# A change to a kernel

A Trainium2 kernel in raw Bass. Each change is traced through the code before it is run; then its result is given, and at the end why.

## The reference

~~~python
import numpy as np
import jax
import jax.numpy as jnp
def _softmax(x, axis=-1):
    return jax.nn.softmax(x, axis=axis)
def _gelu(x):
    return jax.nn.gelu(x, approximate=True)
def _silu(x):
    return jax.nn.silu(x)
def _sigmoid(x):
    return jax.nn.sigmoid(x)
def _layernorm(x, axis=-1, eps=1e-05):
    m = jnp.mean(x, axis=axis, keepdims=True)
    v = jnp.var(x, axis=axis, keepdims=True)
    return (x - m) / jnp.sqrt(v + eps)
def _scatter_add(tgt, idx, src, axis=0):
    return tgt.at[idx].add(src)
def _segment_sum(src, seg, n):
    return jax.ops.segment_sum(src, seg, n)
kernel_name = 'mk_recurrent_d1_jaxref_r4_983f5b'
def setup_inputs(seed: int=0):
    np.random.seed(seed)
    _w = jnp.asarray
    def _L0_attn_setup():
        import jax, jax.numpy as jnp
        import numpy as np
        N_HEADS = 16
        WINDOW = 128
        EPS = 1e-06
        NEG_INF = -1e+30
        def _l2norm(t):
            n = jnp.sqrt(jnp.sum(t * t, axis=-1, keepdims=True))
            return t / jnp.maximum(n, EPS)
        key = jax.random.key(seed)
        ks = jax.random.split(key, 5)
        B, T, D = (2, 512, 256)
        scale = 1.0 / np.sqrt(D)
        return {'x': jax.random.normal(ks[0], (B, T, D), dtype=jnp.float32), 'Wq': jax.random.normal(ks[1], (D, D), dtype=jnp.float32) * scale, 'Wk': jax.random.normal(ks[2], (D, D), dtype=jnp.float32) * scale, 'Wv': jax.random.normal(ks[3], (D, D), dtype=jnp.float32) * scale, 'Wo': jax.random.normal(ks[4], (D, D), dtype=jnp.float32) * scale}
    _L0_attn_in = _L0_attn_setup()
    def _L0_ffn_setup():
        import jax, jax.numpy as jnp
        import numpy as np
        BLOCK = 16
        _GRID = jnp.array([0.0, 0.5, 1.0, 1.5, 2.0, 3.0, 4.0, 6.0], dtype=jnp.float32)
        _MID = jnp.array([0.25, 0.75, 1.25, 1.75, 2.5, 3.5, 5.0], dtype=jnp.float32)
        def fp4_quant_dequant(x):
            shape = x.shape
            xb = x.reshape(shape[:-1] + (shape[-1] // BLOCK, BLOCK))
            scale = jnp.max(jnp.abs(xb), axis=-1, keepdims=True) / 6.0
            scale = jnp.maximum(scale, jnp.float32(1e-12))
            xn = xb / scale
            idx = jnp.searchsorted(_MID, jnp.abs(xn))
            q = _GRID[idx] * jnp.sign(xn) * scale
            return q.reshape(shape)
        def fp4_linear(x, w):
            xq = fp4_quant_dequant(x)
            wq = fp4_quant_dequant(w)
            return jnp.einsum('bsk,nk->bsn', xq, wq)
        key = jax.random.key(seed)
        k1, k2, k3, k4 = jax.random.split(key, 4)
        H, I = (256, 704)
        x = jax.random.normal(k1, (4, 1024, H), dtype=jnp.float32)
        w_gate = jax.random.normal(k2, (I, H), dtype=jnp.float32) * 0.02
        w_up = jax.random.normal(k3, (I, H), dtype=jnp.float32) * 0.02
        w_down = jax.random.normal(k4, (H, I), dtype=jnp.float32) * 0.02
        return {'x': x, 'w_gate': w_gate, 'w_up': w_up, 'w_down': w_down}
    _L0_ffn_in = _L0_ffn_setup()
    _d = {'L0_attn_x': _L0_attn_in['x'], 'L0_attn_Wq': _L0_attn_in['Wq'], 'L0_attn_Wk': _L0_attn_in['Wk'], 'L0_attn_Wv': _L0_attn_in['Wv'], 'L0_attn_Wo': _L0_attn_in['Wo'], 'L0_ffn_w_gate': _L0_ffn_in['w_gate'], 'L0_ffn_w_up': _L0_ffn_in['w_up'], 'L0_ffn_w_down': _L0_ffn_in['w_down']}
    _x0 = _d['L0_attn_x']
    _d['L0_attn_x'] = jax.random.normal(jax.random.fold_in(jax.random.key(seed), 1), (2, 2048, 256), dtype=_x0.dtype)
    del _x0
    return _d
def reference(L0_attn_x, L0_attn_Wq, L0_attn_Wk, L0_attn_Wv, L0_attn_Wo, L0_ffn_w_gate, L0_ffn_w_up, L0_ffn_w_down):
    def _L0_attn_ref(x, Wq, Wk, Wv, Wo):
        import jax, jax.numpy as jnp
        import numpy as np
        N_HEADS = 16
        WINDOW = 128
        EPS = 1e-06
        NEG_INF = -1e+30
        def _l2norm(t):
            n = jnp.sqrt(jnp.sum(t * t, axis=-1, keepdims=True))
            return t / jnp.maximum(n, EPS)
        B, T, D = x.shape
        H, hd = (N_HEADS, D // N_HEADS)
        def proj(W):
            return jnp.einsum('btd,ed->bte', x, W).reshape(B, T, H, hd).transpose(0, 2, 1, 3)
        q = _l2norm(proj(Wq))
        k = _l2norm(proj(Wk))
        v = proj(Wv)
        attn = jnp.einsum('bhqd,bhkd->bhqk', q, k)
        pos = jnp.arange(T)
        rel = pos[None, :] - pos[:, None]
        mask = (rel < 0) | (rel >= WINDOW)
        base = jnp.linspace(0.0, 1.0, H, dtype=x.dtype)
        slopes = jnp.power(jnp.asarray(2.0, x.dtype), -(8.0 * base))
        alibi = -jnp.abs(rel).astype(x.dtype)[None, :, :] * slopes[:, None, None]
        bias = jnp.where(mask[None, :, :], jnp.asarray(NEG_INF, x.dtype), alibi)
        attn = jax.nn.softmax(attn + bias[None], axis=-1)
        out = jnp.einsum('bhqk,bhkd->bhqd', attn, v)
        out = out.transpose(0, 2, 1, 3).reshape(B, T, D)
        return jnp.einsum('btd,ed->bte', out, Wo)
    def _L0_ffn_ref(x, w_gate, w_up, w_down):
        import jax, jax.numpy as jnp
        import numpy as np
        BLOCK = 16
        _GRID = jnp.array([0.0, 0.5, 1.0, 1.5, 2.0, 3.0, 4.0, 6.0], dtype=jnp.float32)
        _MID = jnp.array([0.25, 0.75, 1.25, 1.75, 2.5, 3.5, 5.0], dtype=jnp.float32)
        def fp4_quant_dequant(x):
            shape = x.shape
            xb = x.reshape(shape[:-1] + (shape[-1] // BLOCK, BLOCK))
            scale = jnp.max(jnp.abs(xb), axis=-1, keepdims=True) / 6.0
            scale = jnp.maximum(scale, jnp.float32(1e-12))
            xn = xb / scale
            idx = jnp.searchsorted(_MID, jnp.abs(xn))
            q = _GRID[idx] * jnp.sign(xn) * scale
            return q.reshape(shape)
        def fp4_linear(x, w):
            xq = fp4_quant_dequant(x)
            wq = fp4_quant_dequant(w)
            return jnp.einsum('bsk,nk->bsn', xq, wq)
        gate = fp4_linear(x, w_gate)
        y = fp4_linear(x, w_up)
        h = jax.nn.silu(gate) * y
        return fp4_linear(h, w_down)
    x = L0_attn_x
    xn = _layernorm(x, axis=-1)
    s = _L0_attn_ref(xn, L0_attn_Wq, L0_attn_Wk, L0_attn_Wv, L0_attn_Wo)
    g = _silu(_L0_ffn_ref(xn, L0_ffn_w_gate, L0_ffn_w_up, L0_ffn_w_down))
    x = x + s * g
    return x
_drawn_inputs = setup_inputs
def setup_inputs(seed=0):
    import zlib
    import numpy as np
    out = dict(_drawn_inputs(seed))
    spreads = {}
    factors = {'L0_attn_Wq': 8.0,
     'L0_attn_Wk': 8.0,
     'L0_attn_Wv': 8.0,
     'L0_attn_Wo': 8.0,
     'L0_ffn_w_gate': 8.0,
     'L0_ffn_w_up': 8.0,
     'L0_ffn_w_down': 8.0}
    for name, (base, spread) in spreads.items():
        noise = np.random.default_rng([zlib.crc32(name.encode()), seed]).standard_normal(out[name].shape)
        drawn = base * np.exp(spread * noise) if base else spread * noise
        out[name] = jnp.asarray(drawn.astype(out[name].dtype))
    for name, factor in factors.items():
        out[name] = (out[name] * factor).astype(out[name].dtype)
    return out
~~~

## The kernel

This version passes the check below. Parts that the changes do not touch are left out, as marked.

~~~python
import math
from contextlib import ExitStack
import numpy as np
import concourse.bass as bass
from concourse import mybir
F32, F32R, F16, I32 = mybir.dt.float32, mybir.dt.float32r, mybir.dt.float16, mybir.dt.int32
ALU = mybir.AluOpType
ACT = mybir.ActivationFunctionType
AX = mybir.AxisListType.X
P = 128
BATCH, SEQ, D = 2, 2048, 256
HEADS, HD = 16, 16
FF = 704
QB = 16
TILES = BATCH * SEQ // P
TPB = SEQ // P
KT = D // P
FT = math.ceil(FF / P)
FP = FT * P
HALF = FF // 2
GU_ROWS = 2 * FF // P
LN_EPS, NORM_EPS, SCALE_MIN = 1e-5, 1e-6, 1e-12
STEP_BITS = 0x40800000
MAGIC_A, MAGIC_B = 1.5 * 2**21, 1.5 * 2**22
TIE = 1.0 + 2.0**-22
RSQRT_SEED = 1597463007.0
BIAS_CENTRE = 80
X_GROUP = 4
X_RING = 16
# ... lines 30 to 35 stand in the diff
    with ctx:
        def sb(name, shape, dt=F32):
            return ctx.enter_context(nc.sbuf_tensor(name, shape, dt))
        def sem(name):
            return ctx.enter_context(nc.semaphore(name))
        x_all = sb("x_all", [P, X_RING, D])
        ident = sb("ident", [P, P])
        ident16 = sb("ident16", [P, P], F16)
        wproj = [sb(f"wproj_{p}", [P, KT, 4 * D], F32R) for p in ("hi", "lo")]
# ... lines 45 to 51 stand in the diff
        qk_stack = sb("qk_stack", [P, 2 * HEADS, 4, HD], F16)
        qk_sq = sb("qk_sq", [P, 2 * HEADS, HD])
        qk_raw = sb("qk_raw", [P, 2 * HEADS, HD])
        qk_unit = sb("qk_unit", [P, 2 * HEADS, HD])
        stats = sb("stats", [P, 6])
        moments = [sb(f"moments{i}", [P, 2]) for i in range(3)]
        NS = 2 * HEADS + 1
        ss = sb("ss", [P, NS])
        rsq = [sb(f"rsq{i}", [P, NS]) for i in range(2)]
        newton = sb("newton", [P, NS])
        rstd = sb("rstd", [P, 3])
        xn = [sb(f"xn{i}", [P, D]) for i in range(2)]
        xq = [sb(f"xq{i}", [P, D]) for i in range(2)]
        class Scratch:
            def __init__(self, tag, width):
                self.amax = sb(f"{tag}_amax", [P, width // QB])
                self.scale = sb(f"{tag}_scale", [P, width // QB])
                self.wide = sb(f"{tag}_wide", [P, width // QB])
                self.rscale = sb(f"{tag}_rscale", [P, width // QB])
                self.norm = sb(f"{tag}_norm", [P, width])
                self.magic = sb(f"{tag}_magic", [P, width])
        sx, sh = Scratch("sx", D), Scratch("sh", FF)
        xnT = [[sb(f"xnT{p}{i}", [P, KT, P], F32R) for p in ("hi", "lo")] for i in range(2)]
        xqT = [[sb(f"xqT{p}{i}", [P, KT, P], F32R) for p in ("hi", "lo")] for i in range(2)]
        gate = [sb(f"gate{i}", [P, HALF]) for i in range(2)]
        h_raw = [sb(f"h_raw{i}", [P, FF]) for i in range(2)]
        h_q = [sb(f"h_q{i}", [P, FP]) for i in range(2)]
        hT = [sb(f"hT_{p}", [P, FT, P], F32R) for p in ("hi", "lo")]
        ffn_gate = [sb(f"ffn_gate{i}", [P, D]) for i in range(FG_BUFS)]
        pv_t = sb("pv_t", [P, HEADS // 4, P])
        den = sb("den", [P, HEADS])
# ... lines 83 to 89 stand in the diff
        esem = {e: sem(f"s_{e}") for e in ENG}
        s_load = {n: sem(f"s_load_{n}") for n in
                  ["wproj", "wg", "wu", "wd", "keyfac", "ident", *[f"x{i}" for i in range(X_LOADS)]]}
        s_store = [sem(f"s_store{i}") for i in range(Y_BUFS)]
        at = {("load", n): (s, 16) for n, s in s_load.items()}
        steps = {e: [] for e in [*ENG, "sync"]}
        fresh = {e: [] for e in ENG}
        def step(eng, fn, waits=(), name=None):
            fresh[eng].append((fn, [w for w in waits if w is not None], name))
        held = {e: {} for e in ENG}
        def settle(order={}):
            for eng, queued in fresh.items():
                groups, group = {}, []
                for s in queued:
                    group.append(s)
                    if s[2] is not None:
                        groups[s[2][0]] = groups.get(s[2][0], []) + group
                        if eng not in order:
                            steps[eng] += group
                        group = []
                assert not group
                if eng in order:
                    for label in order[eng].split():
                        if label[0] == "<":
                            steps[eng] += held[eng].pop(label[1:], [])
                            held[eng][label[1:]] = groups.pop(label[1:], [])
                        else:
                            steps[eng] += groups.pop(label, [])
                    assert not groups, (eng, list(groups))
                queued.clear()
        def emit(eng, engine):
            for fn, waits, name in steps[eng]:
# ... lines 122 to 126 left out
        def v(fn, waits=(), name=None): step("dve", fn, waits, name)
        def a(fn, waits=(), name=None): step("act", fn, waits, name)
        def g(fn, waits=(), name=None): step("pool", fn, waits, name)
        def pe(fn, waits=(), name=None): step("pe", fn, waits, name)
        bank_reader = [None] * BANKS
        turn = [0]
        def take(last_reader):
            b = turn[0] % BANKS
            turn[0] += 1
            free, bank_reader[b] = bank_reader[b], last_reader
            return bank[b], free
# ... lines 138 to 141 left out
        def quantise(tag, t, src, dst, s, src_ready, dst_free, mul):
            width = src.shape[1]
            n = width // QB
            amax, scale, wide, rscale = (z[:, 0:n] for z in (s.amax, s.scale, s.wide, s.rscale))
            norm, magic = s.norm[:, 0:width], s.magic[:, 0:width]
            k = lambda w: (f"{w}.{tag}", t)
            v(lambda e: e.tensor_reduce(amax, blocks(src), AX, ALU.max, apply_absolute_value=True),
              [src_ready, s.free], k("amax"))
            v(lambda e: e.tensor_scalar(scale, amax, 1.0 / 6.0, SCALE_MIN, ALU.mult, ALU.max),
              [k("amax")], k("scale"))
            v(lambda e: e.tensor_scalar(wide, scale, TIE, None, ALU.mult), [k("scale")], k("wide"))
            v(lambda e: e.reciprocal(rscale, wide), [k("wide")], k("rscale"))
            step(mul, lambda e: e.tensor_tensor(blocks(norm), blocks(src), per_block(rscale, n), ALU.mult),
                 [k("rscale")], k("norm"))
            v(lambda e: e.tensor_scalar(magic.bitcast(I32), norm.bitcast(I32), STEP_BITS, None,
                                        ALU.bitwise_and), [k("norm")], k("bits"))
            a(lambda e: e.activation(magic, magic, ACT.Copy, bias=MAGIC_B, scale=MAGIC_A),
              [k("bits")], k("magic"))
            step(mul, lambda e: e.tensor_tensor(norm, norm, magic, ALU.add), [k("magic")], k("up"))
            step(mul, lambda e: e.tensor_tensor(norm, norm, magic, ALU.subtract), [k("up")], k("grid"))
            step(mul, lambda e: e.tensor_tensor(blocks(dst), blocks(norm), per_block(scale, n), ALU.mult),
                 [k("grid"), dst_free], k("q"))
            s.free = k("q")
        sx.free = sh.free = None
        def transpose_split(tag, t, srcs, hi, lo, src_ready, dst_free):
            cols = P * len(srcs)
            b, free = take((f"lo.{tag}", t))
            for j, s in enumerate(srcs):
                pe(lambda e, j=j, s=s: e.transpose(b[:, j * P:(j + 1) * P], s, ident[:]),
                   [*src_ready, ("load", "ident"), free] if j == 0 else (),
                   (f"tr.{tag}", t) if j == len(srcs) - 1 else None)
            a(lambda e: e.activation(hi, b[:, 0:cols], ACT.Copy), [(f"tr.{tag}", t), dst_free], (f"hi.{tag}", t))
            v(lambda e: e.tensor_tensor(lo, b[:, 0:cols], hi.bitcast(F32), ALU.subtract),
              [(f"hi.{tag}", t)], (f"lo.{tag}", t))
        def product(out, lhs, rhs, lo, hi, kts, waits, name, free):
            terms = [(0, 0), (0, 1), (1, 0)]
            n = 0
            for kt in range(kts):
                for i, j in terms:
                    first, last = n == 0, n == kts * 3 - 1
                    pe(lambda e, i=i, j=j, kt=kt, first=first, last=last:
                       e.matmul(out, lhs[i][:, kt, :], rhs[j][:, kt, lo:hi], start=first, stop=last),
                       [*waits, free] if first else (), name if last else None)
# ... lines 185 to 235 stand in the diff
        flat = lambda z: z[:].rearrange("p k n -> p (k n)")
        per_head = lambda z, n: z.rearrange("p (h o) -> p h o", o=1).to_broadcast([P, n, HD])
        def ln_stats(t):
            m = moments[t % 3]
            v(lambda e: e.bn_stats(stats[:], x_all[:, t % X_RING, :]),
              [("load", f"x{t // X_GROUP}"), since(t - 1, "moments")], ("stats", t))
            v(lambda e: e.bn_aggr(m[:], stats[:]), [("stats", t)], ("moments", t))
            v(lambda e: e.tensor_scalar(ss[:, 2 * HEADS:NS], m[:, 1:2], LN_EPS, None, ALU.add),
              [("moments", t)], ("var", t))
        def keep_rstd(t, r, ready):
            v(lambda e: e.tensor_copy(rstd[:, t % 3:t % 3 + 1], r), [ready], ("rstd", t))
        def x_norm(t):
            m = moments[t % 3]
            v(lambda e: e.tensor_scalar(xn[t % 2][:], x_all[:, t % X_RING, :], m[:, 0:1],
                                        rstd[:, t % 3:t % 3 + 1], ALU.subtract, ALU.mult),
              [("rstd", t), since(t - 2, "tr.xn")], ("xn", t))
            quantise("x", t, xn[t % 2][:], xq[t % 2][:], sx, ("xn", t), since(t - 2, "tr.xq"), "dve")
        def x_transposes(t):
            transpose_split("xn", t, [xn[t % 2][:, k * P:(k + 1) * P] for k in range(KT)],
                            *map(flat, xnT[t % 2]), [("xn", t)], since(t - 2, "v_mm"))
            transpose_split("xq", t, [xq[t % 2][:, k * P:(k + 1) * P] for k in range(KT)],
                            *map(flat, xqT[t % 2]), [("q.x", t)], since(t - 2, "up_mm1"))
        def projections(t):
# ... lines 259 to 265 stand in the diff
            a(lambda e: e.activation(qk_raw[:], qk, ACT.Copy), [since(t - 1, "unit")], ("qk_raw", t))
            v(lambda e: e.tensor_reduce(ss[:, 0:2 * HEADS], qk_sq[:], AX, ALU.add), [("qk_sq", t)], ("ss_raw", t))
            v(lambda e: e.tensor_scalar(ss[:, 0:2 * HEADS], ss[:, 0:2 * HEADS], NORM_EPS**2, None, ALU.max),
              [("ss_raw", t)], ("ss", t))
            more = t + 2 < TILES
            if more:
                ln_stats(t + 2)
            n = NS if more else 2 * HEADS
            r, done = rsqrt("rs", t, ss[:, 0:n], n, [("ss", t), since(t + 2, "var")])
            if more:
                keep_rstd(t + 2, r[:, 2 * HEADS:NS], done)
            unit = qk_unit[:]
            v(lambda e: e.tensor_tensor(unit, qk_raw[:], per_head(r[:, 0:2 * HEADS], 2 * HEADS), ALU.mult),
              [done, ("qk_raw", t), since(t - 1, "hi_k2")], ("unit", t))
            q_, k_ = slice(0, HEADS), slice(HEADS, 2 * HEADS)
            hi = qk_stack[:, :, 0, :]
            a(lambda e: e.activation(hi, unit, ACT.Copy), [("unit", t), since(t - 1, "kT_mm")], ("hi_qk", t))
            v(lambda e: e.tensor_tensor(qk_stack[:, q_, 2, :], unit[:, q_], hi[:, q_], ALU.subtract),
              [("hi_qk", t)], ("lo_q", t))
            v(lambda e: e.tensor_tensor(qk_stack[:, k_, 1, :], unit[:, k_], hi[:, k_], ALU.subtract),
              [("hi_qk", t)], ("lo_k", t))
# ... lines 287 to 296 stand in the diff
                    ("kT", HEADS, k_slots[:, t % K_SLOTS], [("lo_k", t), ("hi_k2", t)], since(t - K_SLOTS, "scores3"))):
                b, free = take((nm, t))
                b16 = b[:].bitcast(F16).rearrange("p (h n) -> p h n", n=P)
                for pr in range(HEADS // 2):
                    src = qk_stack[:, h0 + 2 * pr:h0 + 2 * pr + 2, :, :].rearrange("p h s d -> p (h s d)")
# ... lines 302 to 308 stand in the diff
            return (0 if own < prev else 1), slice(lo, hi + 1, hi - lo)
        def scores(j, grp):
            own, pair = halves(j)
            first = j % TPB == 0
            older = (f"exp{grp - 1}", j) if grp else since(j - 1, "exp3")
            for n in range(GRP):
                e_, b_ = divmod(n, 2)
                head = grp * GRP + n
                r = slice(64 * b_, 64 * b_ + 3 * HD)
# ... lines 318 to 322 left out
                pe(lambda e, out=out, keys=keys, qs=qs: e.matmul(out, keys, qs, start=True, stop=True),
                   [("qT", j), ("kT", j), older] if n == 0 else (), (f"scores{grp}", j) if n == GRP - 1 else None)
            side = slice(own, own + 1) if first else slice(0, 2)
            src = sc[:, :, :, side, :].rearrange("p b e h q -> p (b e) h q")
            dst = probs[j % P_BUFS][:, grp, :, side, :]
            a(lambda e: e.activation(dst, src, ACT.Exp),
              [(f"scores{grp}", j), since(j - P_BUFS, "pv") or ("lo.wd4", 0)], (f"exp{grp}", j))
            own_p = probs[j % P_BUFS][:, grp, :, own, :]
            prev_p = probs[j % P_BUFS][:, grp, :, 1 - own, :]
            g(lambda e: e.affine_select(out=own_p, in_=own_p, compare_op=ALU.is_ge, fill=0.0, base=0,
                                        pattern=[[0, GRP], [-1, P]], channel_multiplier=1),
              [(f"exp{grp}", j)], (f"mask_own{grp}", j))
            if not first:
                g(lambda e: e.affine_select(out=prev_p, in_=prev_p, compare_op=ALU.is_gt, fill=0.0, base=0,
                                            pattern=[[0, GRP], [1, P]], channel_multiplier=-1),
                  [(f"exp{grp}", j)], (f"mask_prev{grp}", j))
        def attend(i):
            last = i % TPB == TPB - 1
            b, free = take(("pv_t", i))
            own = halves(i)[0]
            waits = [("v_own", i), ("mask_own3", i), free]
            if not last:
                nxt = 1 - halves(i + 1)[0]
                waits += [("v_next", i + 1), ("mask_prev3", i + 1)]
            for grp in range(4):
                for part in range(1 if last else 2):
                    for n in range(GRP):
# ... lines 350 to 354 left out
                        pe(lambda e, n=n, grp=grp, pr=pr, va=va, part=part: e.matmul(
                            b[32 * n:32 * n + 32, grp * P:(grp + 1) * P], va, pr,
                            start=part == 0, stop=part == 1 or last),
                           waits, ("pv", i) if done else None)
# ... lines 359 to 361 left out
        def normalise(i):
            b, free = take(("att", i))
# ... lines 364 to 374 left out
        def output(i):
            bo, free = take(("gated", i))
# ... lines 377 to 380 left out
            g(lambda e: e.tensor_tensor(yb[:], yb[:], x_all[:, i % X_RING, :], ALU.add), [("gated", i)], ("y", i))
# ... lines 382 to 384 left out
            nxt = i // X_GROUP + X_RING // X_GROUP
            if i % X_GROUP == X_GROUP - 1 and nxt < X_LOADS:
                load(f"x{nxt}", *xg(nxt), [("y", i)])
        def gate_up(t, half):
            lo, hi = half * HALF, (half + 1) * HALF
            bg, free = take((f"silu{half}", t))
            product(bg[:, 0:HALF], xqT[t % 2], wgu, lo, hi, KT, [("lo.xq", t), ("lo.wgu18", 0)],
                    (f"gate_mm{half}", t), free)
            bu, free = take((f"h{half}", t))
            product(bu[:, 0:HALF], xqT[t % 2], wgu, FF + lo, FF + hi, KT, (), (f"up_mm{half}", t), free)
            a(lambda e: e.activation(gate[half][:], bg[:, 0:HALF], ACT.Silu),
              [(f"gate_mm{half}", t), since(t - 1, f"h{half}")], (f"silu{half}", t))
            v(lambda e: e.tensor_tensor(h_raw[t % 2][:, lo:hi], bu[:, 0:HALF], gate[half][:], ALU.mult),
              [(f"silu{half}", t), (f"up_mm{half}", t), since(t - 2, "norm.h")], (f"h{half}", t))
        def h_quantise(t):
            quantise("h", t, h_raw[t % 2][:], h_q[t % 2][:, 0:FF], sh, ("h1", t), since(t - 2, "tr.h1"), "pool")
        def h_transposes(t):
            for part, (k0, k1) in enumerate(((0, 4), (4, FT))):
                transpose_split(f"h{part}", t, [h_q[t % 2][:, k * P:(k + 1) * P] for k in range(k0, k1)],
                                *[z[:, k0:k1, :].rearrange("p k n -> p (k n)") for z in hT],
                                [("q.h", t), ("pad_h", t % 2)], since(t - 1, "down_mm"))
        def down(t):
            b, free = take(("down", t))
            product(b[:, 0:D], hT, wdn, 0, D, FT, [("lo.h1", t), ("lo.wd4", 0)], ("down_mm", t), free)
            fg = ffn_gate[t % FG_BUFS][:]
            a(lambda e: e.activation(fg, b[:, 0:D], ACT.Copy), [("down_mm", t), since(t - FG_BUFS, "gated")], ("down", t))
        def down_silu(t):
            fg = ffn_gate[t % FG_BUFS][:]
            a(lambda e: e.activation(fg, fg, ACT.Silu), [("down", t)], ("ffn_gate", t))
        for t in (0, 1):
            ln_stats(t)
# ... lines 416 to 479 stand in the diff
            if 0 <= t - 4:
                output(t - 4)
            if 0 <= t - 1 < TILES:
                scores(t - 1, 0)
            if t < TILES:
                gate_up(t, 0)
            if 0 <= t - 1 < TILES:
                h_transposes(t - 1)
# ... lines 488 to 494 left out
            if t + 1 < TILES:
                x_transposes(t + 1)
            if t + 2 < TILES:
                x_norm(t + 2)
            if 0 <= t - 1 < TILES:
                down(t - 1)
                scores(t - 1, 2)
            if 0 <= t - 2 < TILES:
                down_silu(t - 2)
            if 0 <= t - 3 < TILES:
                normalise(t - 3)
            if t < TILES:
                stack_transposes(t)
            if 0 <= t - 1 < TILES:
                scores(t - 1, 3)
# ... lines 510 to 515 stand in the diff
        for eng in ENG:
            n = 0
            for _, _, name in steps[eng]:
                if name is not None:
                    n += 1
                    at[name] = (esem[eng], n)
        with nc.Block() as block:
            @block.tensor
            def _(e): emit("pe", e)
            @block.vector
            def _(e): emit("dve", e)
            @block.scalar
            def _(e): emit("act", e)
            @block.gpsimd
            def _(e): emit("pool", e)
            @block.sync
            def _(e):
                emit("sync", e)
                for i in range(Y_BUFS):
                    e.wait_ge(s_store[i], 16 * len(range(i, TILES, Y_BUFS)))
def kernel(L0_attn_x, L0_attn_Wq, L0_attn_Wk, L0_attn_Wv, L0_attn_Wo, L0_ffn_w_gate, L0_ffn_w_up, L0_ffn_w_down):
# ... lines 537 to 543 stand in the diff
            [np.asarray(w).T for w in (L0_attn_Wq, L0_attn_Wk, L0_attn_Wv, L0_attn_Wo)], axis=1)),
        "wg": np.ascontiguousarray(L0_ffn_w_gate),
        "wu": np.ascontiguousarray(L0_ffn_w_up),
        "wd": np.ascontiguousarray(L0_ffn_w_down),
        "key_factors": np.exp(-slopes * offset).astype(np.float32),
        "identity": np.eye(P, dtype=np.float32),
    }
    nc = bacc.Bacc("TRN2", target_bir_lowering=False, num_devices=1)
    aps = [nc.dram_tensor(n, v.shape, mybir.dt.from_np(v.dtype), kind="ExternalInput").ap() for n, v in arrays.items()]
    out = nc.dram_tensor("out", (BATCH * SEQ, D), F32, kind="ExternalOutput").ap()
    build(nc, *aps, out)
    r = run_bass_kernel_spmd(nc, [arrays], core_ids=[0])
    return r.results[0]["out"].reshape(BATCH, SEQ, D)
~~~

## The check

Each version is built for the chip and then run in the instruction-level simulator with its race detector on. The run must end, and the outputs must be finite and agree with the reference within bounds. A version can fail by a data race, a semaphore race, a deadlock, NaN or inf, wrong values, a read of memory that it has not written, or a refusal by the build. The simulator fills memory that was never written with NaN and refuses most reads of bytes that still belong to an earlier tile.

## Change 1, to the kernel above

~~~diff
--- before.py
+++ after.py
@@ -30,6 +30,7 @@
 P_BUFS, Q_SLOTS, K_SLOTS, V_SLOTS, Y_BUFS, FG_BUFS = 3, 4, 2, 4, 3, 4
 X_LOADS = TILES // X_GROUP
 GRP = 4
+GU_LOTS = [(0, 3, "dve"), (3, 5, "pool"), (5, 7, "dve"), (7, 9, "pool"), (9, GU_ROWS, "dve")]
 BANKS = 6
 def build(nc, x_d, wproj_d, wg_d, wu_d, wd_d, keyfac_d, ident_d, out_d):
     ctx = ExitStack()
@@ -45,7 +46,8 @@
         wgu = [sb(f"wgu_{p}", [P, KT, 2 * FF], F32R) for p in ("hi", "lo")]
         wdn = [sb(f"wdn_{p}", [P, FT, D], F32R) for p in ("hi", "lo")]
         keyfac = sb("keyfac", [P, 2, HEADS])
-        probs = [sb(f"probs{i}", [P, HEADS // GRP, GRP, 2, P]) for i in range(P_BUFS)]
+        probs_all = sb("probs", [P, P_BUFS, HEADS // GRP, GRP, 2, P])
+        probs = [probs_all[:, i] for i in range(P_BUFS)]
         q_slots = sb("q_slots", [P, Q_SLOTS, HEADS // 2, P], F16)
         k_slots = sb("k_slots", [P, K_SLOTS, HEADS // 2, P], F16)
         vals = sb("vals", [P, V_SLOTS, 2, HEADS, 32])
@@ -83,7 +85,7 @@
         att = sb("att", [P, D])
         attT = [sb(f"attT_{p}", [P, KT, P], F32R) for p in ("hi", "lo")]
         y = [sb(f"y{i}", [P, D]) for i in range(Y_BUFS)]
-        stage = [b[:].rearrange("p a b c d -> p (a b c d)") for b in probs]
+        stage = probs_all[:].rearrange("p i a b c d -> p (i a b c d)")
         sc = ctx.enter_context(nc.psum_tensor("scores", [P, 2, 2, 2, P], F32))
         bank = [ctx.enter_context(nc.psum_tensor(f"bank{i}", [P, 512], F32)) for i in range(BANKS)]
         ENG = {"pe": nc.tensor, "dve": nc.vector, "act": nc.scalar, "pool": nc.gpsimd}
@@ -185,51 +187,55 @@
                     n += 1
         def rsqrt(tag, t, src, n, ready):
             k = lambda w: (f"{w}.{tag}", t)
-            r0, r1, tmp = rsq[0][:, 0:n], rsq[1][:, 0:n], newton[:, 0:n]
-            v(lambda e: e.tensor_scalar(r0.bitcast(I32), src.bitcast(I32), -0.5, RSQRT_SEED,
+            y0, z, tmp = rsq[0][:, 0:n], rsq[1][:, 0:n], newton[:, 0:n]
+            c = 3.0 / 8.0
+            v(lambda e: e.tensor_scalar(y0.bitcast(I32), src.bitcast(I32), -0.5, RSQRT_SEED,
                                         ALU.mult, ALU.add), ready, k("seed"))
-            cur, other, prev = r0, r1, k("seed")
-            for i in range(3):
-                v(lambda e, c=cur: e.tensor_tensor(tmp, c, c, ALU.mult), [prev], k(f"sq{i}"))
-                v(lambda e: e.scalar_tensor_tensor(tmp, tmp, -0.5, src, ALU.mult, ALU.mult),
-                  [k(f"sq{i}")], k(f"hx{i}"))
-                v(lambda e, c=cur, o=other: e.scalar_tensor_tensor(o, tmp, 1.5, c, ALU.add, ALU.mult),
-                  [k(f"hx{i}")], k(f"it{i}"))
-                cur, other, prev = other, cur, k(f"it{i}")
-            return cur, prev
+            v(lambda e: e.tensor_tensor(tmp, y0, y0, ALU.mult), [k("seed")], k("rs1"))
+            v(lambda e: e.tensor_tensor(tmp, tmp, src, ALU.mult), [k("rs1")], k("rs2"))
+            v(lambda e: e.scalar_tensor_tensor(tmp, tmp, -10.0 / 3.0, tmp, ALU.add, ALU.mult), [k("rs2")], k("rs3"))
+            v(lambda e: e.scalar_tensor_tensor(z, tmp, 5.0, y0, ALU.add, ALU.mult), [k("rs3")], k("rs4"))
+            v(lambda e: e.tensor_tensor(tmp, z, z, ALU.mult), [k("rs4")], k("rs5"))
+            v(lambda e: e.scalar_tensor_tensor(tmp, tmp, -0.5 * c**3, src, ALU.mult, ALU.mult), [k("rs5")], k("rs6"))
+            v(lambda e: e.scalar_tensor_tensor(y0, tmp, 1.5 * c, z, ALU.add, ALU.mult), [k("rs6")], k("root"))
+            return y0, k("root")
         def sync(fn, waits=()):
             steps["sync"].append((fn, list(waits), None))
         def load(name, dst, src, waits=()):
             sync(lambda e: e.dma_start(dst, src).then_inc(s_load[name], 16), waits)
-        stage_raw = stage[0][:, 0:GU_ROWS * D]
-        stage_dn = stage[2][:, 0:2 * FF]
-        stage_proj = stage[2][:, 2 * FF:2 * FF + KT * 4 * D]
+        n_gu, n_dn, n_pr = GU_ROWS * D, 2 * FF, KT * 4 * D
+        cuts = np.cumsum([0, n_gu, n_gu, n_dn, n_dn, n_pr, 4 * n_gu // QB, 4 * n_dn // QB])
+        gu_raw, gu_magic, dn_raw, dn_magic, pr_raw, gu_small, dn_small = (
+            stage[:, c0:c1] for c0, c1 in zip(cuts, cuts[1:]))
         xg = lambda i: (x_all[:, i * X_GROUP % X_RING:i * X_GROUP % X_RING + X_GROUP, :],
                         x_d[i * X_GROUP * P:(i + 1) * X_GROUP * P, :].rearrange("(t p) d -> p t d", p=P))
         load("x0", *xg(0))
-        load("ident", ident[:], ident_d)
+        load("wproj", pr_raw.rearrange("p (k n) -> p k n", k=KT), wproj_d.rearrange("(k p) n -> p k n", p=P))
         half_rows = FF // P
         rest = FF - half_rows * P
-        raw_t = stage_raw.rearrange("p (r d) -> p r d", d=D)
+        raw_t = gu_raw.rearrange("p (r d) -> p r d", d=D)
         load("wg", raw_t[:, 0:half_rows, :], wg_d[0:half_rows * P, :].rearrange("(r p) d -> p r d", p=P))
         load("wg", raw_t[0:rest, half_rows, :], wg_d[half_rows * P:FF, :])
         load("wu", raw_t[rest:P, half_rows, :], wu_d[0:P - rest, :])
         load("wu", raw_t[:, half_rows + 1:GU_ROWS, :], wu_d[P - rest:FF, :].rearrange("(r p) d -> p r d", p=P))
         at[("load", "wg")] = (s_load["wg"], 32)
         at[("load", "wu")] = (s_load["wu"], 32)
-        load("wproj", stage_proj.rearrange("p (k n) -> p k n", k=KT), wproj_d.rearrange("(k p) n -> p k n", p=P))
-        load("wd", stage_dn.rearrange("p (r f) -> p r f", f=FF), wd_d.rearrange("(r p) f -> p r f", p=P))
-        load("keyfac", keyfac[:], keyfac_d)
+        load("wd", dn_raw.rearrange("p (r f) -> p r f", f=FF), wd_d.rearrange("(r p) f -> p r f", p=P))
         for i in range(1, X_RING // X_GROUP):
             load(f"x{i}", *xg(i))
+        for n, dst, src in (("ident", ident, ident_d), ("keyfac", keyfac, keyfac_d)):
+            steps["act"].append((lambda e, n=n, dst=dst, src=src: e.dma_start(dst[:], src).then_inc(s_load[n], 16),
+                                 [], None))
         g(lambda e: e.memset(qk_stack[:, :, 3, :], 0.0), (), ("pad_stack", 0))
         g(lambda e: e.memset(vals[:, :, :, :, HD:32], 0.0), (), ("pad_vals", 0))
         for i in range(2):
             g(lambda e, i=i: e.memset(h_q[i][:, FF:FP], 0.0), (), ("pad_h", i))
             g(lambda e, i=i: e.memset(wdn[i][:, FT - 1, :].bitcast(F32), 0.0), (), ("pad_wdn", i))
-        v(lambda e: e.tensor_copy(ident16[:], ident[:]), [("load", "ident")], ("ident16", 0))
+        a(lambda e: e.activation(ident16[:], ident[:], ACT.Copy), [("load", "ident")], ("ident16", 0))
         for s in range(V_SLOTS):
-            v(lambda e, s=s: e.tensor_copy(vals[:, s, :, :, HD], keyfac[:]),
+            g(lambda e, s=s: e.tensor_copy(vals[:, s, 0, :, HD], keyfac[:, 0]),
+              [("pad_vals", 0), ("load", "keyfac")], ("ones", s))
+            g(lambda e, s=s: e.tensor_tensor(vals[:, s, 1, :, HD], keyfac[:, 0], keyfac[:, 1], ALU.mult),
               [("pad_vals", 0), ("load", "keyfac")], ("ones", s))
         def since(t, name):
             return (name, t) if 0 <= t < TILES else None
@@ -259,7 +265,7 @@
             xT = xnT[t % 2]
             b, free = take(("qk_raw", t))
             product(b[:], xT, wproj, 0, 2 * D, KT, [("lo.xn", t), ("lo.wproj", KT - 1)], ("qk_mm", t), free)
-            bv, free = take(("v_next", t))
+            bv, free = take(("v_own", t))
             product(bv[:, 0:D], xT, wproj, 2 * D, 3 * D, KT, (), ("v_mm", t), free)
             qk = b[:].rearrange("p (h d) -> p h d", d=HD)
             a(lambda e: e.activation(qk_sq[:], qk, ACT.Square), [("qk_mm", t), since(t - 1, "ss_raw")], ("qk_sq", t))
@@ -287,10 +293,11 @@
             a(lambda e: e.activation(qk_stack[:, q_, 1, :], unit[:, q_], ACT.Copy), (), ("hi_q2", t))
             a(lambda e: e.activation(qk_stack[:, k_, 2, :], unit[:, k_], ACT.Copy), (), ("hi_k2", t))
             val = bv[:, 0:D].rearrange("p (h d) -> p h d", d=HD)
-            for j, nm in enumerate(("v_own", "v_next")):
-                v(lambda e, j=j: e.tensor_tensor(vals[:, t % V_SLOTS, j, :, 0:HD], val,
-                                                 per_head(keyfac[:, j, :], HEADS), ALU.mult),
-                  [("v_mm", t), ("ones", t % V_SLOTS), since(t - V_SLOTS, "pv")], (nm, t))
+            mine, nxt = (vals[:, t % V_SLOTS, j, :, 0:HD] for j in range(2))
+            v(lambda e: e.tensor_tensor(mine, val, per_head(keyfac[:, 0], HEADS), ALU.mult),
+              [("v_mm", t), ("ones", t % V_SLOTS), since(t - V_SLOTS, "pv")], ("v_own", t))
+            g(lambda e: e.tensor_tensor(nxt, mine, per_head(keyfac[:, 1], HEADS), ALU.mult),
+              [("v_own", t)], ("v_next", t))
         def stack_transposes(t):
             for nm, h0, dst, waits, old in (
                     ("qT", 0, q_slots[:, t % Q_SLOTS], [("lo_q", t), ("hi_q2", t)], since(t - Q_SLOTS + 1, "scores3")),
@@ -302,7 +309,10 @@
                     pe(lambda e, pr=pr, src=src, b16=b16: e.transpose(b16[:, pr, :], src, ident16[:]),
                        [*waits, ("pad_stack", 0), ("ident16", 0), free] if pr == 0 else (),
                        (nm + "_mm", t) if pr == HEADS // 2 - 1 else None)
-                v(lambda e, dst=dst, b16=b16: e.tensor_copy(dst, b16), [(nm + "_mm", t), old], (nm, t))
+                if nm == "qT":
+                    v(lambda e, dst=dst, b16=b16: e.tensor_copy(dst, b16), [(nm + "_mm", t), old], (nm, t))
+                else:
+                    a(lambda e, dst=dst, b16=b16: e.activation(dst, b16, ACT.Copy), [(nm + "_mm", t), old], (nm, t))
         def halves(j):
             own, prev = j % Q_SLOTS, (j - 1) % Q_SLOTS
             lo, hi = min(own, prev), max(own, prev)
@@ -416,64 +426,70 @@
             r, done = rsqrt("ln", t, ss[:, 2 * HEADS:NS], 1, [("var", t)])
             keep_rstd(t, r, done)
         x_norm(0)
+        for kt in range(KT):
+            raw = pr_raw.rearrange("p (k n) -> p k n", k=KT)[:, kt, :]
+            a(lambda e, kt=kt, raw=raw: e.activation(wproj[0][:, kt, :], raw, ACT.Copy), [("load", "wproj")], ("hi.wproj", kt))
+            v(lambda e, kt=kt, raw=raw: e.tensor_tensor(wproj[1][:, kt, :], raw, wproj[0][:, kt, :].bitcast(F32),
+                                                       ALU.subtract), [("hi.wproj", kt)], ("lo.wproj", kt))
+        x_norm(1)
         class Staging:
             free = None
-        wst = Staging()
-        n_gu, n_dn = GU_ROWS * D, 2 * FF
-        small = stage[1][:, n_gu:n_gu + 4 * (n_gu // QB)].rearrange("p (a n) -> p a n", a=4)
-        wst.amax, wst.scale, wst.wide, wst.rscale = (small[:, i, :] for i in range(4))
-        magic_rows = (stage[0].shape[1] - n_gu) // D
-        wst.magic = stage[0][:, n_gu:n_gu + magic_rows * D]
-        lots = [(r, min(r + magic_rows, GU_ROWS)) for r in range(0, GU_ROWS, magic_rows)]
-        for i, (r0, r1) in enumerate(lots):
-            wst.norm = stage[1][:, r0 * D:r1 * D]
-            raw = stage_raw[:, r0 * D:r1 * D]
-            quantise("wgu", i, raw, raw, wst, ("load", "wg") if r1 * P <= FF else ("load", "wu"), None, "dve")
+            def __init__(self, raw, magic, small, c0, c1):
+                self.norm, self.magic = raw[:, c0:c1], magic[:, c0:c1]
+                small = small.rearrange("p (a n) -> p a n", a=4)[:, :, c0 // QB:c1 // QB]
+                self.amax, self.scale, self.wide, self.rscale = (small[:, i, :] for i in range(4))
+        settle()
+        lots = [f"wgu{i}" for i in range(len(GU_LOTS))]
+        for lot, (r0, r1, mul) in zip(lots, GU_LOTS):
+            s = Staging(gu_raw, gu_magic, gu_small, r0 * D, r1 * D)
+            quantise(lot, 0, s.norm, s.norm, s, ("load", "wg") if r1 * P <= FF else ("load", "wu"), None, mul)
+        s = Staging(dn_raw, dn_magic, dn_small, 0, n_dn)
+        quantise("wd", 0, s.norm, s.norm, s, ("load", "wd"), None, "pool")
+        settle({"dve": """amax.wgu0 scale.wgu0 wide.wgu0 rscale.wgu0 norm.wgu0 amax.wgu1 bits.wgu0 scale.wgu1
+                          wide.wgu1 rscale.wgu1 up.wgu0 grid.wgu0 q.wgu0 bits.wgu1
+                          amax.wgu2 scale.wgu2 wide.wgu2 rscale.wgu2 norm.wgu2 amax.wgu3 bits.wgu2 scale.wgu3
+                          wide.wgu3 rscale.wgu3 up.wgu2 grid.wgu2 q.wgu2 bits.wgu3
+                          amax.wgu4 scale.wgu4 wide.wgu4 rscale.wgu4 norm.wgu4 amax.wd bits.wgu4 scale.wd
+                          wide.wd rscale.wd up.wgu4 grid.wgu4 q.wgu4 bits.wd""",
+                "act": """magic.wgu0 magic.wgu1 magic.wgu2 magic.wgu3 magic.wgu4 magic.wd"""})
+        x_transposes(0)
         for kt in range(KT):
             for r0 in range(0, GU_ROWS, 4):
                 r1 = min(r0 + 4, GU_ROWS)
+                ready = [(f"q.{lot}", 0) for lot, (a0, a1, _) in zip(lots, GU_LOTS) if a0 < r1 and r0 < a1]
                 transpose_split(f"wgu{kt}{r0}", 0, [raw_t[:, r, kt * P:(kt + 1) * P] for r in range(r0, r1)],
-                                *[z[:, kt, r0 * P:r1 * P] for z in wgu], [("q.wgu", len(lots) - 1)], None)
-        for kt in range(KT):
-            raw = stage_proj.rearrange("p (k n) -> p k n", k=KT)[:, kt, :]
-            a(lambda e, kt=kt, raw=raw: e.activation(wproj[0][:, kt, :], raw, ACT.Copy), [("load", "wproj")], ("hi.wproj", kt))
-            v(lambda e, kt=kt, raw=raw: e.tensor_tensor(wproj[1][:, kt, :], raw, wproj[0][:, kt, :].bitcast(F32),
-                                                       ALU.subtract), [("hi.wproj", kt)], ("lo.wproj", kt))
-        wst.norm, wst.magic = stage[1][:, 0:n_dn], stage[1][:, n_dn:2 * n_dn]
-        quantise("wd", 0, stage_dn, stage_dn, wst, ("load", "wd"), None, "dve")
-        dq_t = stage_dn.rearrange("p (r f) -> p r f", f=FF)
-        for k0 in range(0, FT, 2):
-            b, free = take((f"lo.wd{k0}", 0))
-            for j, (k, r) in enumerate(((k, r) for k in (k0, k0 + 1) for r in range(2))):
-                w = min(P, FF - k * P)
-                pe(lambda e, j=j, k=k, r=r, w=w, b=b: e.transpose(
-                    b[0:w, j * P:(j + 1) * P], dq_t[:, r, k * P:k * P + w], ident[:]),
-                   [("q.wd", 0), free] if j == 0 else (), (f"tr.wd{k0}", 0) if j == 3 else None)
-            part = lambda k: (min(P, FF - k * P), slice((k - k0) * D, (k - k0 + 1) * D))
-            for k in (k0, k0 + 1):
-                w, c = part(k)
-                a(lambda e, k=k, w=w, c=c, b=b: e.activation(wdn[0][0:w, k, :], b[0:w, c], ACT.Copy),
-                  [(f"tr.wd{k0}", 0), ("pad_wdn", 1)], (f"hi.wd{k}", 0))
-            for k in (k0, k0 + 1):
-                w, c = part(k)
-                v(lambda e, k=k, w=w, c=c, b=b: e.tensor_tensor(
-                    wdn[1][0:w, k, :], b[0:w, c], wdn[0][0:w, k, :].bitcast(F32), ALU.subtract),
-                  [(f"hi.wd{k0 + 1}", 0)], (f"lo.wd{k0}", 0))
-        x_transposes(0)
+                                *[z[:, kt, r0 * P:r1 * P] for z in wgu], ready, None)
         settle()
+        def down_weights():
+            dq_t = dn_raw.rearrange("p (r f) -> p r f", f=FF)
+            for k0 in range(0, FT, 2):
+                b, free = take((f"lo.wd{k0}", 0))
+                for j, (k, r) in enumerate(((k, r) for k in (k0, k0 + 1) for r in range(2))):
+                    w = min(P, FF - k * P)
+                    pe(lambda e, j=j, k=k, r=r, w=w, b=b: e.transpose(
+                        b[0:w, j * P:(j + 1) * P], dq_t[:, r, k * P:k * P + w], ident[:]),
+                       [("q.wd", 0), free] if j == 0 else (), (f"tr.wd{k0}", 0) if j == 3 else None)
+                part = lambda k: (min(P, FF - k * P), slice((k - k0) * D, (k - k0 + 1) * D))
+                for k in (k0, k0 + 1):
+                    w, c = part(k)
+                    a(lambda e, k=k, w=w, c=c, b=b: e.activation(wdn[0][0:w, k, :], b[0:w, c], ACT.Copy),
+                      [(f"tr.wd{k0}", 0), ("pad_wdn", 1)], (f"hi.wd{k}", 0))
+                for k in (k0, k0 + 1):
+                    w, c = part(k)
+                    v(lambda e, k=k, w=w, c=c, b=b: e.tensor_tensor(
+                        wdn[1][0:w, k, :], b[0:w, c], wdn[0][0:w, k, :].bitcast(F32), ALU.subtract),
+                      [(f"hi.wd{k0 + 1}", 0)], (f"lo.wd{k0}", 0))
         ORDER = {
-            "dve": """stats moments var ss_raw ss v_own seed.rs v_next sq0.rs gated hx0.rs
-                      it0.rs lo.h0 sq1.rs lo.h1 hx1.rs it1.rs sq2.rs hx2.rs it2.rs unit rstd
+            "dve": """stats moments var ss_raw ss v_own seed.rs gated rs1.rs <up.x rs2.rs <grid.x
+                      rs3.rs lo.h0 rs4.rs lo.h1 rs5.rs <q.x rs6.rs root.rs unit rstd
                       h0 h1 amax.h scale.h lo_q wide.h lo_k rscale.h
                       xn amax.x scale.x lo.xn wide.x lo.xq rscale.x norm.x bits.x bits.h den att
-                      qT kT lo.att up.x grid.x q.x""",
+                      qT lo.att""",
             "act": """<exp3 qk_sq qk_raw exp0 hi.h0 hi.h1 silu0 silu1 ffn_gate
-                      hi_qk exp1 pv_t hi_q2 hi_k2 hi.xn hi.xq exp2 magic.h magic.x down hi.att""",
-            "pool": """<mask_own2 <mask_prev2 <mask_own3 <mask_prev3 y mask_own0 mask_prev0
+                      hi_qk exp1 pv_t hi_q2 hi_k2 hi.xn hi.xq magic.h exp2 magic.x down kT hi.att""",
+            "pool": """<mask_own2 <mask_prev2 v_next <mask_own3 <mask_prev3 y mask_own0 mask_prev0
                        norm.h mask_own1 mask_prev1 up.h grid.h q.h""",
         }
-        x_norm(1)
-        settle()
         for t in range(TILES + 4):
             if t < TILES:
                 projections(t)
@@ -510,6 +526,9 @@
             if 0 <= t - 3 < TILES:
                 att_transposes(t - 3)
             settle(ORDER)
+            if t == 0:
+                down_weights()
+                settle()
         for eng in ENG:
             for group in held[eng].values():
                 steps[eng] += group
@@ -537,7 +556,7 @@
     import concourse.bacc as bacc
     from concourse.bass_utils import run_bass_kernel_spmd
     slopes = 2.0 ** (-8.0 * np.linspace(0.0, 1.0, HEADS))
-    offset = np.arange(P)[:, None, None] + P * np.arange(2)[None, :, None] - BIAS_CENTRE
+    offset = np.stack([np.arange(P) - BIAS_CENTRE, np.full(P, P)], axis=1)[:, :, None]
     arrays = {
         "x": np.ascontiguousarray(L0_attn_x).reshape(BATCH * SEQ, D),
         "wproj": np.ascontiguousarray(np.concatenate(
~~~

### Trace

1. Hunks in order.
- `GU_LOTS`: five row lots over GU_ROWS = 11.
- `probs_all` replaces three probs tensors; `stage` becomes one flat view of it.
- `rsqrt`: one cubic step plus one Newton step, buffers rsq[0], rsq[1], newton.
- Loads: wproj moves forward; ident and keyfac go to the ACT queue; `cuts` divides `stage`.
- `ident16` moves to ACT; the `ones` columns of `vals` move to Pool, two instructions per slot.
- `projections`: the reader of bank `bv` becomes `v_own`; `v_next` is made on Pool from `mine`.
- `kT` evacuation moves to ACT.
- Prologue: split lots, explicit orders, `down_weights()` after t == 0, new `ORDER`.
- Host: column 1 of `offset` becomes the constant P, so `key_factors` holds a per-key factor and a tile factor.

2. Space in `stage`. n_gu = 11*256 = 2816, n_dn = 1408, n_pr = 2048, gu_small = 704, dn_small = 352. The sum is 5632 + 2816 + 2048 + 1056 = 11552 floats, against 3*4*4*2*128 = 12288. The regions are disjoint, and SBUF use does not grow. Closed.

3. Who may overwrite `stage`? `exp` for j = 0, 1, 2 waits `("lo.wd4", 0)`. FT = 6 gives k0 = 0, 2, 4, so lo.wd4 is the last group. It waits hi.wd5, which waits tr.wd4; PE runs that after all the wgu transposes. Those wait the q.wgu groups they overlap, and each q follows its own magic and scale reads. The wproj reads precede on ACT and DVE. `scores(0, ...)` is first traced at t = 1, after `down_weights()`. For j = 3, `pv` of 0 is the wait. Closed by `since(j - P_BUFS, "pv") or ("lo.wd4", 0)`.

4. Rsqrt arithmetic. With u = x*y0², rs3 gives u² - 10u/3 and rs4 gives z = y0*(u² - 10u/3 + 5). Multiplied by 3/8 this is y0*(15/8 - 10u/8 + 3u²/8), the cubic step. The last line gives z*(1.5c - 0.5c³*x*z²), which is Newton on c*z. A seed error near 3.4% falls to about 1e-4 and then near 1e-8. `y0` is overwritten only after rs4 read it, and rs6 follows. Closed.

5. Lots. Rows 0-3 and 3-5 end at 384 and 640, not above 704, so they wait wg; rows 5-7 end at 896 and wait wu. Row 5 also holds wg bytes: DVE already waited wg at 32 in amax.wgu0, and the Pool norms wait on DVE. The explicit DVE list names amax, scale, wide, rscale and bits for all six groups, and norm, up, grid and q for lots 0, 2 and 4 only, matching `mul`. No group is left for `assert not groups`. Is there a circle? bits.wgu1 needs norm.wgu1 on Pool, which needs only rscale.wgu1, listed earlier. The same holds for wgu3 and wd.

6. `ones` is given twice under one name per slot. `at[name]` keeps the later count, so a waiter sees both writes. `pad_vals` precedes. Closed.

7. `vals` reuse. `v_next` waits `("v_own", t)`, and v_own waited pv(t-4). Does v_own(t) overwrite `mine` while v_next(t-4) still reads it? pv(t-4) waited v_next(t-3) when tile t-4 is not the last of its batch. At a batch end, such as t-4 = 15, pv(15) waits `mask_own3` of 15, a Pool instruction. In the Pool order `v_next` of trip 15 comes before `<mask_own3` of that trip and before the mask_own3 of tile 15, which is traced at trip 16 and held to trip 17. Does Pool program order suffice? The Trainium skill's GPSIMD page warns that the cores are not ordered against each other between instructions, but completion joins all cores and core k serves its own partitions; these are partition-local operands. The Pool counter is a single semaphore. No failure is found here. Bank `bv` is now read by v_own alone, and GpSimd touches only SBUF, as the PSUM page requires.

8. `kT` on ACT reads F16 from PSUM and writes F16 SBUF, legal because the PSUM page allows ScalarE reads of any dtype. kT(t) waits scores3(t-2), a PE group of trip t-1, whose exp2 is earlier on ACT. `hi.att` follows kT, and `lo.att` is last on DVE. No circle shows.

9. Held `up.x`, `grid.x`, `q.x`. Trip t traces x_norm(t+2) and issues these in trip t+1. `<q.x` stands before lo.xq and before amax.x, so x_transposes(t+1) and the reuse of `sx` are served. At t = 0, q.x of tile 1 came from the prologue. Closed.

10. Are the new key factors equal to the old? Old column 1 was exp(-slope*(k + 128 - 80)). New column 1 is exp(-slope*128), to be multiplied by exp(-slope*(k - 80)). Algebraically equal, and the shape [P,2,16] fits keyfac. Range is another matter: slopes run from 2^0 = 1 to 2^-8. For head 0, exp(-128) = 2.6e-56. The smallest float32 subnormal is 1.4e-45. `np.exp(-slopes * offset).astype(np.float32)` therefore stores exactly 0 for head 0. Head 1 has slope 0.691, exp(-88.4) about 4e-39, subnormal yet representable.

11. Does that zero matter? The old value for k = 0, head 0 was exp(-48) = 1.4e-21, well inside float32. Now `e.tensor_tensor(nxt, mine, per_head(keyfac[:, 1], HEADS), ALU.mult)` gives 0 for all of head 0, and the `ones` column of part 1 is 0 too. The own mask keeps key - query >= 0, and the prev mask keeps query - key > 0 against the following tile's keys; `attend(i)` waits `("v_next", i + 1)` for them. The lines choosing `va` are left out, but the waits and `part` fix its role.
Query 127 of a tile should weigh its own key 1 and the next tile's keys 0.37, 0.14, 0.05 and so on, times exp(q·k). With zeros, only its own key remains. Roughly 37% of its softmax mass in head 0 is lost, about 14% for query 126 and 5% for query 125.

12. Is the result finite? The denominator for query 127 keeps exp(-47) = 3.9e-21 times exp(q·k), nonzero. The largest value, exp(80) = 5.5e34 times v of about 8, stays under float32 maximum. So no NaN or inf arises.

13. Size of the error. Wv and Wo are scaled by 8, so v has spread near 8. Head 0 averages the fewest keys, so it carries a large share of s. s is then multiplied by a large g. Rows at the end of 30 of the 32 tiles (all but each batch's last) are off by tens of percent in s. Over all rows this is a few percent rms, far above rounding.

14. Weighing. The waits, banks and aliasing close; the riskiest ordering, exp over the staged weights, is closed by lo.wd4. The factor underflow is certain on every schedule and data set. The forecast is a run that ends with finite outputs that differ from the reference near tile ends through head 0.

Verdict before the run: it gives wrong values (chance of passing: 5 in 100).

### Result

The version gave wrong values.

~~~text
output 0 (2, 2048, 256): relative error 3.323e-02 (under 2e-2 is asked for); farthest at (1, 639, 44): -2294.814208984375 for -1173.2310791015625
~~~

## Trying a fix

Steps 10 and 11 found it. Row 639 is 4*128 + 127, the query they predict as worst; the kernel's -2294.81 stands against -1173.23, at 3.323e-02 overall. A repair needs the 128-step in factors float32 can hold: exp(-64*slope) applied twice, with the `ones` column taken whole.

~~~diff
--- before.py
+++ after.py
@@ -46,5 +46,5 @@
         wgu = [sb(f"wgu_{p}", [P, KT, 2 * FF], F32R) for p in ("hi", "lo")]
         wdn = [sb(f"wdn_{p}", [P, FT, D], F32R) for p in ("hi", "lo")]
-        keyfac = sb("keyfac", [P, 2, HEADS])
+        keyfac = sb("keyfac", [P, 3, HEADS])
         probs_all = sb("probs", [P, P_BUFS, HEADS // GRP, GRP, 2, P])
         probs = [probs_all[:, i] for i in range(P_BUFS)]
@@ -236,5 +236,5 @@
             g(lambda e, s=s: e.tensor_copy(vals[:, s, 0, :, HD], keyfac[:, 0]),
               [("pad_vals", 0), ("load", "keyfac")], ("ones", s))
-            g(lambda e, s=s: e.tensor_tensor(vals[:, s, 1, :, HD], keyfac[:, 0], keyfac[:, 1], ALU.mult),
+            g(lambda e, s=s: e.tensor_copy(vals[:, s, 1, :, HD], keyfac[:, 2]),
               [("pad_vals", 0), ("load", "keyfac")], ("ones", s))
         def since(t, name):
@@ -298,5 +298,7 @@
               [("v_mm", t), ("ones", t % V_SLOTS), since(t - V_SLOTS, "pv")], ("v_own", t))
             g(lambda e: e.tensor_tensor(nxt, mine, per_head(keyfac[:, 1], HEADS), ALU.mult),
-              [("v_own", t)], ("v_next", t))
+              [("v_own", t)], ("v_half", t))
+            g(lambda e: e.tensor_tensor(nxt, nxt, per_head(keyfac[:, 1], HEADS), ALU.mult),
+              [("v_half", t)], ("v_next", t))
         def stack_transposes(t):
             for nm, h0, dst, waits, old in (
@@ -488,5 +490,5 @@
             "act": """<exp3 qk_sq qk_raw exp0 hi.h0 hi.h1 silu0 silu1 ffn_gate
                       hi_qk exp1 pv_t hi_q2 hi_k2 hi.xn hi.xq magic.h exp2 magic.x down kT hi.att""",
-            "pool": """<mask_own2 <mask_prev2 v_next <mask_own3 <mask_prev3 y mask_own0 mask_prev0
+            "pool": """<mask_own2 <mask_prev2 v_half v_next <mask_own3 <mask_prev3 y mask_own0 mask_prev0
                        norm.h mask_own1 mask_prev1 up.h grid.h q.h""",
         }
@@ -557,5 +559,6 @@
     from concourse.bass_utils import run_bass_kernel_spmd
     slopes = 2.0 ** (-8.0 * np.linspace(0.0, 1.0, HEADS))
-    offset = np.stack([np.arange(P) - BIAS_CENTRE, np.full(P, P)], axis=1)[:, :, None]
+    offset = np.stack([np.arange(P) - BIAS_CENTRE, np.full(P, P // 2),
+                       np.arange(P) + P - BIAS_CENTRE], axis=1)[:, :, None]
     arrays = {
         "x": np.ascontiguousarray(L0_attn_x).reshape(BATCH * SEQ, D),
~~~

For head 0, exp(-64) is about 1.6e-28, and exp(80) times it twice gives exp(-48), in range throughout; each intermediate exceeds its final value, so no new underflow matters. Numerator and `ones` column agree to rounding. The added Pool step waits on `v_half`, stands in ORDER and adds no circle. `keyfac` grows by 16 floats per partition, with nearly 2 KB likely free. A second numeric fault hidden behind 3.323e-02 remains possible but unlikely. Chance of passing: 91 in 100.

The patched version passed the check.

The run confirms the patch as a whole: the outputs are within bounds and no race, deadlock or refusal was reported, though it was not run on a chip. It cures the fault, since the factors of the next tile are now in range wherever its weight matters. It keeps the derivation of `nxt` from `mine` on Pool. It gives up the two-column `keyfac` and adds one Pool multiply and wait per tile before `v_next`. The free-space figure stays an estimate.

## Why change 1 failed

The deciding rule is float32 range, and it comes from the code: `.astype(np.float32)` rounds each stored factor alone, before any product is formed. Before the change the host added the tile distance to the key's offset inside the exponent, so the large positive and large negative parts cancelled before rounding. Factors that still rounded to zero there belonged to keys more than 50 positions away from every query that reads them. The zero is made on the host, so a chip would receive it and compute wrong values too (not run).

The trace in hindsight. The forecast before the run was right, and steps 10 and 11 decided it. Step 13 expected "a few percent rms", which is the size that the run showed. Step 11 rested partly on the left-out lines that choose `va`, which it said, and the "tens of percent in s" of step 13 was an estimate. The outputs were finite, as step 12 argued. Neither the failing version nor the patched version was reported for a race or a hang, which agrees with steps 3, 5, 7, 8 and 9 without settling anything about the chip.

To carry over. When one exponential factor is split into a product of stored factors, evaluate each factor alone at the steepest slope in float32, because a product that was in range can contain a factor that is exactly zero.
